# A change to a kernel

A Trainium2 kernel in raw Bass. Each change is traced through the code before it is run; then its result is given, and at the end why.

## The inputs

From the reference program:

~~~python
kernel_name = 'mk_adj_ffn_d1_adj_r2_bff4db'
_drawn_inputs = setup_inputs
def setup_inputs(seed: int=0):
    np.random.seed(seed)
    _w = jnp.asarray
    def _rec_inputs():
        import jax
        import jax.numpy as jnp
        _gk = jax.random.key(seed)
        x = -0.0002928 + 1 * jax.random.normal(jax.random.fold_in(_gk, 1), (64, 128, 128), jnp.float32)
        _w = (1.0 + jnp.arange(128, dtype=jnp.float32)) ** (-0.5)
        _w = _w / _w.mean()
        _pij = jnp.clip(0.03125 * _w[:, None] * _w[None, :], 0.0, 1.0)
        _a = jax.random.uniform(jax.random.fold_in(_gk, 2), (64, 128, 128)) < _pij
        adj = _a.astype(jnp.int32)
        return (x, adj)
    x, adj = _rec_inputs()
    def _L0_gnn_setup():
        import jax, jax.numpy as jnp
        import numpy as np
        ALPHA = 0.2
        NEG_BIG = -9000000000000000.0
        key = jax.random.key(seed)
        k1, k2, k3, k4 = jax.random.split(key, 4)
        B, N, Fin, Fout = (8, 1024, 128, 128)
        h = jax.random.normal(k1, (B, N, Fin), dtype=jnp.float32)
        adj = jax.random.randint(k2, (B, N, N), 0, 2, dtype=jnp.int32)
        gain = 1.414
        limW = gain * np.sqrt(6.0 / (Fin + Fout))
        W = jax.random.uniform(k3, (Fin, Fout), dtype=jnp.float32, minval=-limW, maxval=limW)
        lima = gain * np.sqrt(6.0 / (2 * Fout + 1))
        a = jax.random.uniform(k4, (2 * Fout, 1), dtype=jnp.float32, minval=-lima, maxval=lima)
        return {'h': h, 'adj': adj, 'W': W, 'a': a}
    _L0_gnn_all = _L0_gnn_setup()
    _L0_gnn_in = {k: v for k, v in _L0_gnn_all.items() if k in ('W', 'a')}
    del _L0_gnn_all
    def _L0_ffn_setup():
        import jax, jax.numpy as jnp
        import numpy as np
        D_MODEL = 128
        N_EXPERTS = 16
        HIDDEN = 256
        SCALE = 0.02
        key = jax.random.key(seed)
        ks = jax.random.split(key, 5)
        x = jax.random.normal(ks[0], (4, 4096, D_MODEL), dtype=jnp.float32)
        gate_w = jax.random.normal(ks[1], (D_MODEL, N_EXPERTS), dtype=jnp.float32) * SCALE
        gate_b = jnp.zeros((N_EXPERTS,), dtype=jnp.float32)
        w1 = jax.random.normal(ks[2], (N_EXPERTS, D_MODEL, HIDDEN), dtype=jnp.float32) * SCALE
        w2 = jax.random.normal(ks[3], (N_EXPERTS, D_MODEL, HIDDEN), dtype=jnp.float32) * SCALE
        w3 = jax.random.normal(ks[4], (N_EXPERTS, HIDDEN, D_MODEL), dtype=jnp.float32) * SCALE
        return {'x': x, 'gate_w': gate_w, 'gate_b': gate_b, 'w1': w1, 'w2': w2, 'w3': w3}
    _L0_ffn_all = _L0_ffn_setup()
    _L0_ffn_in = {k: v for k, v in _L0_ffn_all.items() if k in ('gate_w', 'gate_b', 'w1', 'w2', 'w3')}
    del _L0_ffn_all
    return {'x': x, 'adj': adj, 'L0_gnn_W': _L0_gnn_in['W'], 'L0_gnn_a': _L0_gnn_in['a'], 'L0_ffn_gate_w': _L0_ffn_in['gate_w'], 'L0_ffn_gate_b': _L0_ffn_in['gate_b'], 'L0_ffn_w1': _L0_ffn_in['w1'], 'L0_ffn_w2': _L0_ffn_in['w2'], 'L0_ffn_w3': _L0_ffn_in['w3']}
def setup_inputs(seed=0):
    import zlib
    import numpy as np
    out = dict(_drawn_inputs(seed))
    spreads = {'L0_ffn_gate_b': (0.0, 0.8)}
    factors = {'L0_ffn_gate_w': 8.0, 'L0_ffn_w1': 8.0, 'L0_ffn_w2': 8.0, 'L0_ffn_w3': 8.0}
    for name, (base, spread) in spreads.items():
        noise = np.random.default_rng([zlib.crc32(name.encode()), seed]).standard_normal(out[name].shape)
        drawn = base * np.exp(spread * noise) if base else spread * noise
        out[name] = jnp.asarray(drawn.astype(out[name].dtype))
    for name, factor in factors.items():
        out[name] = (out[name] * factor).astype(out[name].dtype)
    return out
~~~

## The kernel

This version passes the check below. Parts that the changes do not touch are left out, as marked.

~~~python
from contextlib import ExitStack
import concourse.bass as bass
from concourse import mybir
F32 = mybir.dt.float32
F16 = mybir.dt.float16
BF16 = mybir.dt.bfloat16
I32 = mybir.dt.int32
U32 = mybir.dt.uint32
ALU = mybir.AluOpType
ACT = mybir.ActivationFunctionType
AX_X = mybir.AxisListType.X
P = 128
EPS = 1e-5
ALPHA = 0.2
NEG_BIG = -9000000000000000.0
def gnn_moe_kernel(nc, x, adj, gnn_w, gnn_a, gate_w, gate_b, w1, w2, w3, out):
    B, N, D = x.shape
    E, _, H = w1.shape
    assert N == P and D == P and H == 2 * P and E == 16
    Q = 4
    GROUPS = B // Q
    TOKENS = B * N
    K = 2
    REGION = TOKENS + P
    assert REGION % P == 0
    NOWHERE = K * TOKENS
    ROW = D + 4
    U = 8
    TILES = -(-(K * TOKENS // P + E - 1) // U) * U
    COUNT_BASE = REGION // P
    rows_dram = nc.dram_tensor("dispatched_rows", [E * REGION + P, ROW], F32).ap()
    result_dram = nc.dram_tensor("expert_results", [K * TOKENS, D], F32).ap()
    ctx = ExitStack()
    with ctx:
        def sb(name, shape, dt):
            return ctx.enter_context(nc.sbuf_tensor(name, shape, dt))
        def sem(name):
            return ctx.enter_context(nc.semaphore(name))
        bank = [ctx.enter_context(nc.psum_tensor(f"bank{i}", [P, 512], F32)) for i in range(8)]
        hT_ps, z_ps, wh_ps, pT_ps, o_ps, h2T_ps, logit_ps, rank_ps = bank
        xT_ps, mlp_ps, gT_ps, y_ps = bank[0:2], bank[2:4], bank[4:6], bank[6:8]
        x_all = sb("x_all", [P, B * D], F32)
        w12 = sb("w12", [P, E * 2 * H], F32)
        w3s = sb("w3s", [P, E * 2 * D], F32)
        ident = sb("ident", [P, P], F32)
        ident_b = sb("ident_b", [P, P], BF16)
        before = sb("before", [P, P], F16)
        ones_h = sb("ones_h", [P, P], F16)
        ones_row = sb("ones_row", [1, P], F32)
        expert_no = sb("expert_no", [P, E], F32)
        dest_all = sb("dest_all", [P, K, B], I32)
        eps_col = sb("eps_col", [P, 1], F32)
        zero_rows = sb("zero_rows", [P, ROW], F32)
        tile_no = sb("tile_no", [P, U], F32)
        region_no = sb("region_no", [P, E], F32)
        gw = sb("gw", [P, D], F32)
# ... lines 57 to 59 left out
        wa_rep = sb("wa_rep", [P, 2, P], F32)
        gate_ws = sb("gate_ws", [P, E], F32)
        bias_row = sb("bias_row", [1, Q, E], F32)
        adj_s = sb("adj_s", [P, 2, Q * N], I32)
        mask = sb("mask", [P, 2, Q * N], BF16)
        x_stats = sb("x_stats", [P, Q, 6], F32)
        x2_stats = sb("x2_stats", [P, Q, 6], F32)
        mv = sb("mv", [P, 2 * Q, 2], F32)
        lnv = sb("lnv", [P, 2 * Q], F32)
        rs0 = sb("rs0", [P, 2 * Q], F32)
# ... lines 70 to 75 stand in the diff
        relu_z = sb("relu_z", [P, Q * N], F32)
        neg_e = sb("neg_e", [P, Q * N], F32)
        neg_max = sb("neg_max", [P, 2, Q], F32)
        prob = sb("prob", [P, Q * N], F32)
        row_sum = sb("row_sum", [P, 2, Q], F32)
        inv_sum = sb("inv_sum", [P, Q], F32)
        probT = sb("probT", [P, Q * N], F32)
        v1m = sb("v1m", [P, Q * D], F32)
        exp_v = sb("exp_v", [P, Q * D], F32)
        pre = sb("pre", [P, Q * D], F32)
        pay = sb("pay", [P, 2, K, Q, ROW], F32)
        h2T = sb("h2T", [P, Q * N], F32)
        logits = sb("logits", [P, Q, E], F32)
        top = sb("top", [P, Q, 8], F32)
        top_i = sb("top_i", [P, Q, 8], U32)
        gap = sb("gap", [P, B], F32)
        chosen = sb("chosen", [P, K, Q, E], F32)
        chosen_h = sb("chosen_h", [P, Q, E], F16)
# ... lines 94 to 102 left out
        end_i = sb("end_i", [P, E], I32)
# ... lines 104 to 116 left out
        rows = sb("rows", [P, U, ROW], F32)
        xT = sb("xT", [P, 2, P], F32)
# ... lines 119 to 122 left out
        S = 4
        res = sb("res", [P, S, K, Q * D], F32)
        X_STARTS = [0, 1, 3]
        X_COUNTS = [1, 2, GROUPS - 3]
        x_in = [sem(f"x_in{i}") for i in range(3)]
        small_in = sem("small_in")
        adj_in = [sem(f"adj_in{i}") for i in range(2)]
        w_in = sem("w_in")
        scattered = [sem(f"scattered{i}") for i in range(2)]
        filled = sem("filled")
        rows_in = [sem(f"rows_in{i}") for i in range(U)]
# ... lines 134 to 143 left out
        mask_done = sem("mask_done")
        stats_done = sem("stats_done")
        rs_done = sem("rs_done")
        h_done = sem("h_done")
        hT_done = sem("hT_done")
        hT_copied = sem("hT_copied")
        z_done = sem("z_done")
        wh_done = sem("wh_done")
        relu_done = sem("relu_done")
        wh_copied = sem("wh_copied")
        e_done = sem("e_done")
        prob_done = sem("prob_done")
        pT_done = sem("pT_done")
        pT_copied = sem("pT_copied")
        o_done = sem("o_done")
        v_done = sem("v_done")
        exp_done = sem("exp_done")
# ... lines 161 to 167 stand in the diff
        chosen_done = sem("chosen_done")
        rank_done = sem("rank_done")
        count_done = sem("count_done")
        pos_done = sem("pos_done")
# ... lines 172 to 177 stand in the diff
        inv_done = sem("inv_done")
        pre_done = sem("pre_done")
        logit_copied = sem("logit_copied")
        top_done = sem("top_done")
        top_i_done = sem("top_i_done")
        gap_done = sem("gap_done")
        each_chosen = sem("each_chosen")
        group_n_done = sem("group_n_done")
        rank_of_done = sem("rank_of_done")
        pos_f_done = sem("pos_f_done")
        total_done = sem("total_done")
        end_done = sem("end_done")
# ... lines 190 to 195 left out
        xT_done = sem("xT_done")
        xT_copied = sem("xT_copied")
        mlp_done = sem("mlp_done")
# ... lines 199 to 204 left out
        gated_done = sem("gated_done")
        both_done = sem("both_done")
        sum_done = sem("sum_done")
        def wait(eng, s, value):
            if not isinstance(value, int) or value > 0:
                eng.wait_ge(s, value)
        def wait_apart(eng, *counts):
            counts = [(s, n if isinstance(n, int) else eng.to_reg(n)) for s, n in counts]
            eng.wait_ge(pool_const, 2)
            for s, n in counts:
                wait(eng, s, n)
        def valid(n, end):
            return not isinstance(n, int) or 0 <= n < end
        def iterations(eng, body):
            for it in range(-1, 3):
                body(it, it % 2)
            with eng.Fori(0, (GROUPS - 4) // 2) as trip:
                body(trip * 2 + 3, 1)
                body(trip * 2 + 4, 0)
# ... lines 224 to 229 stand in the diff
            with eng.Fori(1, TILES // U - 1) as trip:
                for j in range(U):
                    body(trip, j)
# ... lines 233 to 236 left out
        def tile_at(trip, j, ahead):
            trip, j = trip + (j + ahead) // U, (j + ahead) % U
            return trip * U + j, trip, j
        def slot_sent(g, slot):
            return 8 * K * Q * (g - slot)
        def cols(t, g, n=Q * D):
            return t[:, bass.ds(g * n, n)]
        block = ctx.enter_context(nc.Block())
        @block.sync
        def _(sp):
# ... lines 247 to 269 left out
            sp.dma_start(gate_ws[:, :], gate_w).then_inc(small_in, 16)
            for q in range(Q):
                sp.dma_start(bias_row[:, q, :], gate_b.rearrange("(a e) -> a e", a=1)).then_inc(small_in, 16)
# ... lines 273 to 279 left out
                    load_adj(pair * 2 + s, s)
                    load_weights(pair * 2 + s)
            sp.wait_ge(pool_const, 1)
# ... lines 283 to 289 stand in the diff
                sp.wait_ge(s, 16 * K * Q * GROUPS // 2)
            sp.wait_ge(filled, 16 * (E + 1))
            sp.wait_ge(table_done, 1)
            def load_rows(trip, j):
                first = sp.value_load(table_r[j:j + 1, bass.ds(trip, 1)], min_val=0, max_val=E * REGION)
                wait(sp, y_out[j], trip * 16)
                sp.dma_start(rows[:, j, :], rows_dram[bass.ds(first, P), :]).then_inc(rows_in[j], 16)
# ... lines 297 to 301 left out
            for s in y_out:
                sp.wait_ge(s, 16 * TILES // U)
# ... lines 304 to 316 left out
        def _(pool):
# ... lines 318 to 328 left out
                           allow_small_or_imprecise_dtypes=True)
            nc.gpsimd.iota(dest_all[:, :, :], [[TOKENS, K], [N, B]], base=0, channel_multiplier=1)
            nc.gpsimd.iota(count[:, :], [[COUNT_BASE, E]], base=0, channel_multiplier=0,
# ... lines 332 to 339 stand in the diff
                            out=rows_dram, out_offset=bass.IndirectOffsetOnAxis(
                                ap=pos[:, slot, k, q:q + 1].bitcast(U32), axis=0),
                            in_=pay[:, slot, k, q, :], in_offset=None,
                        ).then_inc(scattered[slot], 16)
# ... lines 344 to 346 left out
            def send_y(trip, j):
                wait_apart(pool, (y_copied, trip * U + (j + 1)))
                nc.gpsimd.indirect_dma_start(
                    out=result_dram, out_offset=bass.IndirectOffsetOnAxis(
                        ap=rows[:, j, D:D + 1].bitcast(U32), axis=0),
                    in_=y[:, j, :], in_offset=None, bounds_check=NOWHERE - 1, oob_is_err=False,
                ).then_inc(y_out[j], 16)
# ... lines 354 to 359 stand in the diff
            pe.wait_ge(small_in, 16 * (3 + Q))
            nc.tensor.transpose(hT_ps[:, 0:P], gw[:, :], ident[:, :]).then_inc(gwT_done, 1)
            pe.wait_ge(gwT_copied, 1)
            pe.wait_ge(a_spread, 1)
            for k in range(2):
                last = nc.tensor.matmul(z_ps[:, k * P:(k + 1) * P], gwT[:, :], a_rep[:, k, :], start=True, stop=True)
# ... lines 366 to 371 stand in the diff
                    pe.wait_ge(wh_copied, g + 1)
                    wait(pe, v_done, g)
                    for q in range(Q):
                        last = nc.tensor.matmul(o_ps[:, q * D:(q + 1) * D], probT[:, q * N:(q + 1) * N],
                                                wh[:, 1 - s, q * D:(q + 1) * D], start=True, stop=True)
# ... lines 377 to 393 stand in the diff
                        last = nc.tensor.matmul(rank_ps[:, q * E:(q + 1) * E], ones_h[:, :], count[:, :],
                                                start=False, stop=False, skip_group_check=True)
                        for r in range(q):
                            last = nc.tensor.matmul(rank_ps[:, q * E:(q + 1) * E], ones_h[:, :], chosen_h[:, r, :],
# ... lines 398 to 444 stand in the diff
            nc.tensor.matmul(rank_ps[:, 0:E], ones_h[:, :], count[:, :], start=True, stop=True).then_inc(total_done, 1)
            pe.wait_ge(tab_done, 1)
            for k in range(2):
                last = nc.tensor.transpose(logit_ps[0:U, k * P:(k + 1) * P], tab3[:, k, :], ident[:, :])
            last.then_inc(tabT_done, 1)
# ... lines 450 to 460 stand in the diff
                    pe.wait_ge(xT_copied, n + 1)
# ... lines 462 to 467 stand in the diff
                    wait(pe, hidT_copied, n - 1)
                    for c in range(2):
# ... lines 470 to 472 left out
                n, tr, m = tile_at(trip, j, -2)
                if valid(n, TILES):
                    e = pe.value_load(table_e[m:m + 1, bass.ds(tr, 1)], min_val=0, max_val=E - 1)
                    pe.wait_ge(hidT_copied, n + 1)
                    wait(pe, y_copied, n - 1)
# ... lines 478 to 483 left out
        def _(act):
            act.wait_ge(gwT_done, 1)
# ... lines 486 to 492 stand in the diff
                    wait(act, o_done, g)
                    nc.scalar.activation(probT[:, :], pT_ps[:, :], ACT.Copy).then_inc(pT_copied, 1)
                g = it
                if valid(g, GROUPS):
# ... lines 497 to 502 stand in the diff
                    wait(act, x2_done, g)
                    nc.scalar.activation(exp_v[:, :], v1m[:, :], ACT.Exp, bias=ones_e[:, 0:1]).then_inc(exp_done, 1)
                g = it
                if valid(g, GROUPS):
# ... lines 507 to 514 stand in the diff
                    nc.scalar.activation(lnv[:, :], mv[:, :, 1], ACT.Ln, bias=eps_col[:, 0:1]).then_inc(ln_done, 1)
                    act.wait_ge(ln_done, n)
# ... lines 517 to 552 stand in the diff
                    wait(act, y_out[m], tr * 16)
                    nc.scalar.activation(y[:, m, :], y_ps[m % 2][:, 0:D], ACT.Copy).then_inc(y_copied, 1)
            tiles(act, tile)
            out_v = out.rearrange("b n f -> n b f")
            with act.Fori(0, GROUPS) as g:
                act.wait_ge(sum_done, g + 1)
                act.dma_start(out_v[:, bass.ds(g * Q, Q), :],
                              cols(x_all, g).rearrange("p (q f) -> p q f", q=Q)).then_inc(out_done, 16)
        @block.vector
        def _(dve):
# ... lines 563 to 568 left out
            nc.vector.memset(zero_rows[:, D:ROW].bitcast(I32), NOWHERE).then_inc(dve_const, 1)
# ... lines 570 to 576 left out
            def body(it, s):
                g = it
                if valid(g, GROUPS):
                    wait(dve, hT_done, g)
                    dve.wait_ge(rstd_done, g + 1)
                    for q in range(Q):
                        last = nc.vector.tensor_scalar(h[:, q * D:(q + 1) * D], x_all[:, bass.ds(g * (Q * D) + q * D, D)],
# ... lines 584 to 615 stand in the diff
                    dve.wait_ge(inv_done, g + 1)
                    wait(dve, exp_done, g)
                    nc.vector.tensor_tensor(v1m[:, :].rearrange("p (q d) -> p q d", q=Q),
# ... lines 619 to 627 stand in the diff
                    nc.vector.tensor_tensor(
                        rank_of[:, :, :, :],
                        rank_ps[:, 0:Q * E].rearrange("p (q e) -> p q e", q=Q).unsqueeze(1).to_broadcast([P, K, Q, E]),
                        chosen[:, :, :, :], ALU.mult).then_inc(rank_of_done, 1)
                    dve.wait_ge(group_n_done, g + 1)
# ... lines 633 to 707 stand in the diff
            nc.vector.scalar_tensor_tensor(cnt_i[:, :], rank_ps[:, 0:E], float(P - 1), region_no[:, :],
                                           ALU.add, ALU.subtract).then_inc(tab_step, 1)
# ... lines 710 to 741 left out
            nc.vector.tensor_tensor(gate[:, 1, :], exp_gap[:, :], gate[:, 0, :], ALU.mult).then_inc(gate_step, 1)
            def tile(trip, j):
                n, tr, m = tile_at(trip, j, 0)
                if valid(n, TILES):
                    dve.wait_ge(silu_done, n + 1)
                    wait(dve, hidT_done, n - 1)
                    nc.vector.tensor_tensor(hid[:, m % 2, :], silu[:, m % 2, :], mlp_ps[m % 2][:, H:2 * H], ALU.mult)\
                        .then_inc(hid_done, 1)
                n, tr, m = tile_at(trip, j, -1)
                if valid(n, TILES):
                    dve.wait_ge(hidT_done, n + 1)
                    wait(dve, y_done, n - 1)
# ... lines 754 to 773 stand in the diff
    import concourse.bacc as bacc
    from concourse.bass_utils import run_bass_kernel_spmd
# ... lines 776 to 786 left out
~~~

## The check

Each version is built for the chip and then run in the instruction-level simulator with its race detector on. The run must end, and the outputs must be finite and agree with the reference within bounds. A version can fail by a data race, a semaphore race, a deadlock, NaN or inf, wrong values, a read of memory that it has not written, or a refusal by the build. The simulator fills memory that was never written with NaN and refuses most reads of bytes that still belong to an earlier tile. The race detector takes semaphore waits and drains, with what follows from them, as order. Queue order serves between TensorE's matmuls and transposes, except in the row-tile case below; on another engine it does not order a compute instruction's write after an earlier compute instruction's read, whatever the distance. It also counts as data races, when nothing orders them, two engines on one PSUM bank and 32-partition quadrant, reads included; two matmuls from different row tiles of one tiling mode into one bank and quadrant; and two Pool instructions in which different Q7 cores both read or both write the same 16 partitions, the cores being counted from each operand's start partition. A wait on an engine's compute instruction covers its earlier compute instructions. Most reads of SBUF or PSUM bytes last written under another tensor's name are refused, padding included.

## Change 1, to the kernel above

~~~diff
--- before.py
+++ after.py
@@ -70,6 +70,7 @@
         rs1 = sb("rs1", [P, 2 * Q], F32)
         rs2 = sb("rs2", [P, 2 * Q], F32)
         rstd = sb("rstd", [P, 2 * Q], F32)
+        shift = sb("shift", [P, Q], F32)
         h = sb("h", [P, Q * D], F32)
         hT = sb("hT", [P, Q * N], F32)
         wh = sb("wh", [P, 2, Q * D], F32)
@@ -161,7 +162,6 @@
         x2_done = sem("x2_done")
         pay0_done = sem("pay0_done")
         pay1_done = sem("pay1_done")
-        dest_done = sem("dest_done")
         h2T_done = sem("h2T_done")
         h2T_copied = sem("h2T_copied")
         logit_done = sem("logit_done")
@@ -172,6 +172,7 @@
         ln_done = sem("ln_done")
         rs1_done = sem("rs1_done")
         rs2_done = sem("rs2_done")
+        r_done = sem("r_done")
         rstd_done = sem("rstd_done")
         x_stats_done = sem("x_stats_done")
         x2_stats_done = sem("x2_stats_done")
@@ -224,6 +225,7 @@
             for it in range(GROUPS - 1, GROUPS + 2):
                 body(it, it % 2)
         def tiles(eng, body):
+            body(-1, U - 2)
             body(-1, U - 1)
             for j in range(U):
                 body(0, j)
@@ -283,7 +285,7 @@
             sp.wait_ge(dve_const, 1)
             sp.dma_start(rows_dram[E * REGION:E * REGION + P, :], zero_rows[:, :]).then_inc(filled, 16)
             sp.wait_ge(end_done, 1)
-            with sp.Fori(0, E) as e:
+            with sp.Fori(0, E // 2) as e:
                 end = sp.value_load(end_i[0:1, bass.ds(e, 1)], min_val=0, max_val=E * REGION - P)
                 sp.dma_start(rows_dram[bass.ds(end, P), :], zero_rows[:, :]).then_inc(filled, 16)
             for s in scattered:
@@ -332,8 +334,7 @@
                            allow_small_or_imprecise_dtypes=True).then_inc(pool_const, 1)
             def scatter(g, slot):
                 wait_apart(pool, (pos_done, g + 1),
-                           (pay1_done, g + 1),
-                           (dest_done, g + 1))
+                           (pay1_done, g + 1))
                 for k in range(K):
                     for q in range(Q):
                         nc.gpsimd.indirect_dma_start(
@@ -354,6 +355,11 @@
             with pool.Fori(0, TILES // U) as trip:
                 for j in range(U):
                     send_y(trip, j)
+            with pool.Fori(0, GROUPS // S) as trip:
+                for s in range(S):
+                    pool.wait_ge(gated_done, trip * S + (s + 1))
+                    nc.gpsimd.tensor_tensor(res[:, s, 0, :], res[:, s, 0, :], res[:, s, 1, :], ALU.add)\
+                        .then_inc(both_done, 1)
         @block.tensor
         def _(pe):
             pe.wait_ge(pool_const, 2)
@@ -366,6 +372,27 @@
             last.then_inc(wa_done, 1)
             pe.wait_ge(wa_copied, 1)
             def body(it, s):
+                g = it
+                if valid(g, GROUPS):
+                    pe.wait_ge(h_done, g + 1)
+                    wait(pe, hT_copied, g)
+                    for q in range(Q):
+                        last = nc.tensor.transpose(hT_ps[:, q * N:(q + 1) * N], h[:, q * D:(q + 1) * D], ident[:, :])
+                    last.then_inc(hT_done, 1)
+                g = it - 1
+                if valid(g, GROUPS):
+                    pe.wait_ge(prob_done, g + 1)
+                    wait(pe, pT_copied, g)
+                    for q in range(Q):
+                        last = nc.tensor.transpose(pT_ps[:, q * N:(q + 1) * N], prob[:, q * N:(q + 1) * N], ident[:, :])
+                    last.then_inc(pT_done, 1)
+                g = it - 2
+                if valid(g, GROUPS):
+                    pe.wait_ge(pay0_done, g + 1)
+                    wait(pe, h2T_copied, g)
+                    for q in range(Q):
+                        last = nc.tensor.transpose(h2T_ps[:, q * N:(q + 1) * N], pay[:, s, 0, q, 0:D], ident[:, :])
+                    last.then_inc(h2T_done, 1)
                 g = it - 1
                 if valid(g, GROUPS):
                     pe.wait_ge(pT_copied, g + 1)
@@ -377,17 +404,38 @@
                     last.then_inc(o_done, 1)
                 g = it
                 if valid(g, GROUPS):
-                    pe.wait_ge(h_done, g + 1)
-                    wait(pe, hT_copied, g)
-                    for q in range(Q):
-                        last = nc.tensor.transpose(hT_ps[:, q * N:(q + 1) * N], h[:, q * D:(q + 1) * D], ident[:, :])
-                    last.then_inc(hT_done, 1)
+                    pe.wait_ge(hT_copied, g + 1)
+                    wait(pe, e_done, g)
+                    nc.tensor.matmul(z_ps[:, :], wa_rep[:, 1, :], hT[:, :], start=True, stop=False,
+                                     skip_group_check=True)
+                g = it - 2
+                if valid(g, GROUPS):
+                    pe.wait_ge(h2T_copied, g + 1)
+                    wait(pe, logit_copied, g)
+                    nc.tensor.matmul(logit_ps[:, 0:Q * E], ones_row[:, :], bias_row[:, :, :], start=True, stop=False,
+                                     skip_group_check=True)
+                    for q in range(Q):
+                        last = nc.tensor.matmul(logit_ps[:, q * E:(q + 1) * E], h2T[:, q * N:(q + 1) * N],
+                                                gate_ws[:, :], start=False, stop=(q == Q - 1), skip_group_check=True)
+                    last.then_inc(logit_done, 1)
+                g = it
+                if valid(g, GROUPS):
+                    pe.wait_ge(mask_done, g + 1)
+                    for q in range(Q):
+                        nc.tensor.matmul(z_ps[:, q * N:(q + 1) * N], hT[:, q * N:(q + 1) * N], wa_rep[:, 0, :],
+                                         start=False, stop=False, skip_group_check=True)
+                    nc.tensor.matmul(z_ps[:, :], ident_b[:, :], mask[:, s, :], start=False, stop=True,
+                                     skip_group_check=True).then_inc(z_done, 1)
+                    wait(pe, wh_copied, g)
+                    for q in range(Q):
+                        last = nc.tensor.matmul(wh_ps[:, q * D:(q + 1) * D], hT[:, q * N:(q + 1) * N], gw[:, :],
+                                                start=True, stop=True)
+                    last.then_inc(wh_done, 1)
                 g = it - 2
                 if valid(g, GROUPS):
                     pe.wait_ge(chosen_done, g + 1)
                     wait(pe, count_done, g)
-                    wait(pe, pos_done, g)
-                    every = rank_ps[:, 0:Q * E].rearrange("p (q e) -> p q e", q=Q)
+                    wait(pe, rank_of_done, g)
                     nc.tensor.matmul(rank_ps[:, 0:Q * E], before[:, :], chosen_h[:, :, :], start=True, stop=False,
                                      skip_group_check=True)
                     for q in range(Q):
@@ -398,47 +446,6 @@
                                                     start=False, stop=(q == Q - 1 and r == q - 1),
                                                     skip_group_check=True)
                     last.then_inc(rank_done, 1)
-                g = it
-                if valid(g, GROUPS):
-                    pe.wait_ge(hT_copied, g + 1)
-                    pe.wait_ge(mask_done, g + 1)
-                    wait(pe, e_done, g)
-                    nc.tensor.matmul(z_ps[:, :], wa_rep[:, 1, :], hT[:, :], start=True, stop=False,
-                                     skip_group_check=True)
-                    for q in range(Q):
-                        nc.tensor.matmul(z_ps[:, q * N:(q + 1) * N], hT[:, q * N:(q + 1) * N], wa_rep[:, 0, :],
-                                         start=False, stop=False, skip_group_check=True)
-                    nc.tensor.matmul(z_ps[:, :], ident_b[:, :], mask[:, s, :], start=False, stop=True,
-                                     skip_group_check=True).then_inc(z_done, 1)
-                    wait(pe, wh_copied, g)
-                    for q in range(Q):
-                        last = nc.tensor.matmul(wh_ps[:, q * D:(q + 1) * D], hT[:, q * N:(q + 1) * N], gw[:, :],
-                                                start=True, stop=True)
-                    last.then_inc(wh_done, 1)
-                g = it - 1
-                if valid(g, GROUPS):
-                    pe.wait_ge(pay0_done, g + 1)
-                    wait(pe, h2T_copied, g)
-                    for q in range(Q):
-                        last = nc.tensor.transpose(h2T_ps[:, q * N:(q + 1) * N], pay[:, 1 - s, 0, q, 0:D], ident[:, :])
-                    last.then_inc(h2T_done, 1)
-                g = it
-                if valid(g, GROUPS):
-                    pe.wait_ge(prob_done, g + 1)
-                    wait(pe, pT_copied, g)
-                    for q in range(Q):
-                        last = nc.tensor.transpose(pT_ps[:, q * N:(q + 1) * N], prob[:, q * N:(q + 1) * N], ident[:, :])
-                    last.then_inc(pT_done, 1)
-                g = it - 1
-                if valid(g, GROUPS):
-                    pe.wait_ge(h2T_copied, g + 1)
-                    wait(pe, chosen_done, g)
-                    nc.tensor.matmul(logit_ps[:, 0:Q * E], ones_row[:, :], bias_row[:, :, :], start=True, stop=False,
-                                     skip_group_check=True)
-                    for q in range(Q):
-                        last = nc.tensor.matmul(logit_ps[:, q * E:(q + 1) * E], h2T[:, q * N:(q + 1) * N],
-                                                gate_ws[:, :], start=False, stop=(q == Q - 1), skip_group_check=True)
-                    last.then_inc(logit_done, 1)
             iterations(pe, body)
             pe.wait_ge(count_done, GROUPS)
             pe.wait_ge(pos_done, GROUPS)
@@ -450,11 +457,6 @@
             pe.wait_ge(table_done, 1)
             pe.wait_ge(w_in, 48 * E)
             def tile(trip, j):
-                n, tr, m = tile_at(trip, j, 1)
-                if valid(n, TILES):
-                    pe.wait_ge(rows_in[m], tr * 16 + 16)
-                    wait(pe, xT_copied, n - 1)
-                    nc.tensor.transpose(xT_ps[m % 2][:, 0:P], rows[:, m, 0:D], ident[:, :]).then_inc(xT_done, 1)
                 n, tr, m = tile_at(trip, j, 0)
                 if valid(n, TILES):
                     e = pe.value_load(table_e[m:m + 1, bass.ds(tr, 1)], min_val=0, max_val=E - 1)
@@ -462,6 +464,11 @@
                     wait(pe, hid_done, n - 1)
                     nc.tensor.matmul(mlp_ps[m % 2][:, :], xT[:, m % 2, :], w12[:, bass.ds(e * (2 * H), 2 * H)],
                                      start=True, stop=True).then_inc(mlp_done, 1)
+                n, tr, m = tile_at(trip, j, 2)
+                if valid(n, TILES):
+                    pe.wait_ge(rows_in[m], tr * 16 + 16)
+                    wait(pe, xT_copied, n - 1)
+                    nc.tensor.transpose(xT_ps[m % 2][:, 0:P], rows[:, m, 0:D], ident[:, :]).then_inc(xT_done, 1)
                 n, tr, m = tile_at(trip, j, -1)
                 if valid(n, TILES):
                     pe.wait_ge(hid_done, n + 1)
@@ -486,7 +493,27 @@
             nc.scalar.activation(gwT[:, :], hT_ps[:, 0:P], ACT.Copy).then_inc(gwT_copied, 1)
             act.wait_ge(wa_done, 1)
             nc.scalar.activation(wa_rep[:, :, :], z_ps[:, 0:2 * P], ACT.Copy).then_inc(wa_copied, 1)
+            nc.scalar.preload_act_table_set("natural_log_exp_and_others")
             def body(it, s):
+                g = it - 1
+                if valid(g, GROUPS):
+                    act.wait_ge(e_done, g + 1)
+                    wait(act, pT_done, g)
+                    for q in range(Q):
+                        last = nc.scalar.activation(prob[:, q * N:(q + 1) * N], neg_e[:, q * N:(q + 1) * N], ACT.Exp,
+                                                    bias=neg_max[:, 1 - s, q:q + 1], scale=-1.0,
+                                                    accum_out=row_sum[:, 1 - s, q:q + 1])
+                    last.then_inc(prob_done, 1)
+                g = it - 2
+                if valid(g, GROUPS):
+                    counts = [(rstd_done, g + 3)]
+                    if not isinstance(g, int) or g >= 2:
+                        counts += [(scattered[s], slot_sent(g, s))]
+                    wait_apart(act, *counts)
+                    for q in range(Q):
+                        last = nc.scalar.activation(pay[:, s, 0, q, 0:D], x_all[:, bass.ds(g * (Q * D) + q * D, D)],
+                                                    ACT.Identity, bias=shift[:, q:q + 1], scale=rstd[:, q:q + 1])
+                    last.then_inc(pay0_done, 1)
                 g = it - 1
                 if valid(g, GROUPS):
                     act.wait_ge(pT_done, g + 1)
@@ -497,6 +524,11 @@
                     act.wait_ge(hT_done, g + 1)
                     wait(act, wh_done, g)
                     nc.scalar.activation(hT[:, :], hT_ps[:, :], ACT.Copy).then_inc(hT_copied, 1)
+                g = it - 2
+                if valid(g, GROUPS):
+                    act.wait_ge(h2T_done, g + 1)
+                    wait(act, logit_done, g)
+                    nc.scalar.activation(h2T[:, :], h2T_ps[:, :], ACT.Copy).then_inc(h2T_copied, 1)
                 g = it - 1
                 if valid(g, GROUPS):
                     act.wait_ge(v_done, g + 1)
@@ -507,8 +539,6 @@
                     act.wait_ge(z_done, g + 1)
                     wait(act, e_done, g)
                     nc.scalar.activation(relu_z[:, :], z_ps[:, :], ACT.Relu, scale=1 / ALPHA - 1).then_inc(relu_done, 1)
-                    act.wait_ge(wh_done, g + 1)
-                    nc.scalar.activation(wh[:, s, :], wh_ps[:, :], ACT.Copy, bias=-1.0).then_inc(wh_copied, 1)
                 if valid(it + 1, GROUPS) or valid(it - 1, GROUPS):
                     n = it + 2
                     act.wait_ge(stats_done, n)
@@ -517,36 +547,26 @@
                     nc.scalar.activation(rs0[:, :], lnv[:, :], ACT.Exp, scale=-0.5).then_inc(rs_done, 1)
                 g = it
                 if valid(g, GROUPS):
-                    act.wait_ge(e_done, g + 1)
-                    wait(act, pT_done, g)
-                    for q in range(Q):
-                        last = nc.scalar.activation(prob[:, q * N:(q + 1) * N], neg_e[:, q * N:(q + 1) * N], ACT.Exp,
-                                                    bias=neg_max[:, s, q:q + 1], scale=-1.0,
-                                                    accum_out=row_sum[:, s, q:q + 1])
-                    last.then_inc(prob_done, 1)
-                g = it - 1
-                if valid(g, GROUPS):
-                    act.wait_ge(h2T_done, g + 1)
-                    wait(act, logit_done, g)
-                    nc.scalar.activation(h2T[:, :], h2T_ps[:, :], ACT.Copy).then_inc(h2T_copied, 1)
-                    if not isinstance(g, int) or g >= 2:
-                        act.wait_ge(scattered[1 - s], slot_sent(g, 1 - s))
-                    nc.scalar.activation(pay[:, 1 - s, 1, :, 0:D], pay[:, 1 - s, 0, :, 0:D], ACT.Copy)\
-                        .then_inc(pay1_done, 1)
+                    act.wait_ge(wh_done, g + 1)
+                    nc.scalar.activation(wh[:, s, :], wh_ps[:, :], ACT.Copy, bias=-1.0).then_inc(wh_copied, 1)
             iterations(act, body)
+            act.wait_ge(end_done, 1)
+            with act.Fori(E // 2, E) as e:
+                end = act.value_load(end_i[0:1, bass.ds(e, 1)], min_val=0, max_val=E * REGION - P)
+                act.dma_start(rows_dram[bass.ds(end, P), :], zero_rows[:, :]).then_inc(filled, 16)
             act.wait_ge(gap_done, GROUPS)
             nc.scalar.activation(exp_gap[:, :], gap[:, :], ACT.Exp).then_inc(gap_exp, 1)
             def tile(trip, j):
-                n, tr, m = tile_at(trip, j, 1)
-                if valid(n, TILES):
-                    act.wait_ge(xT_done, n + 1)
-                    wait(act, mlp_done, n - 1)
-                    nc.scalar.activation(xT[:, m % 2, :], xT_ps[m % 2][:, 0:P], ACT.Copy).then_inc(xT_copied, 1)
                 n, tr, m = tile_at(trip, j, 0)
                 if valid(n, TILES):
                     act.wait_ge(mlp_done, n + 1)
                     wait(act, hid_done, n - 1)
                     nc.scalar.activation(silu[:, m % 2, :], mlp_ps[m % 2][:, 0:H], ACT.Silu).then_inc(silu_done, 1)
+                n, tr, m = tile_at(trip, j, 2)
+                if valid(n, TILES):
+                    act.wait_ge(xT_done, n + 1)
+                    wait(act, mlp_done, n - 1)
+                    nc.scalar.activation(xT[:, m % 2, :], xT_ps[m % 2][:, 0:P], ACT.Copy).then_inc(xT_copied, 1)
                 n, tr, m = tile_at(trip, j, -2)
                 if valid(n, TILES):
                     act.wait_ge(y_done, n + 1)
@@ -584,32 +604,32 @@
                                                        mv[:, Q + q, 0:1], rstd[:, Q + q:Q + q + 1],
                                                        ALU.subtract, ALU.mult)
                     last.then_inc(h_done, 1)
-                g = it - 2
-                if valid(g, GROUPS):
-                    dve.wait_ge(logit_done, g + 1)
-                    nc.vector.tensor_copy(logits[:, :, :], logit_ps[:, 0:Q * E]).then_inc(logit_copied, 1)
-                    wait_apart(dve, (logit_copied, g + 1))
-                    for q in range(Q):
-                        last = nc.vector.max(top[:, q, :], logits[:, q, :])
-                    last.then_inc(top_done, 1)
-                    wait_apart(dve, (top_done, g + 1))
-                    for q in range(Q):
-                        last = nc.vector.max_index(top_i[:, q, :], top[:, q, :], logits[:, q, :])
-                    last.then_inc(top_i_done, 1)
-                    nc.vector.tensor_tensor(gap[:, bass.ds(g * Q, Q)], top[:, :, 1], top[:, :, 0], ALU.subtract)\
-                        .then_inc(gap_done, 1)
-                    dve.wait_ge(top_i_done, g + 1)
-                    nc.vector.tensor_tensor(
-                        chosen[:, :, :, :],
-                        expert_no[:, :].unsqueeze(1).unsqueeze(1).to_broadcast([P, K, Q, E]),
-                        top_i[:, :, 0:K].rearrange("p q k -> p k q").unsqueeze(3).to_broadcast([P, K, Q, E]),
-                        ALU.is_equal).then_inc(each_chosen, 1)
-                    dve.wait_ge(each_chosen, g + 1)
-                    wait(dve, rank_done, g)
-                    nc.vector.tensor_tensor(chosen_h[:, :, :], chosen[:, 0, :, :], chosen[:, 1, :, :], ALU.add)\
-                        .then_inc(chosen_done, 1)
+                n = it + 1
+                if valid(n, GROUPS):
+                    for part, start in enumerate(X_STARTS):
+                        if isinstance(n, int) and n == start:
+                            dve.wait_ge(x_in[part], 16 * X_COUNTS[part])
+                    for q in range(Q):
+                        last = nc.vector.bn_stats(x_stats[:, q, :], x_all[:, bass.ds(n * (Q * D) + q * D, D)])
+                    last.then_inc(x_stats_done, 1)
+                    dve.wait_ge(adj_in[1 - s], (n - (1 - s)) * 8 + 16)
+                    wait(dve, z_done, n - 1)
+                    nc.vector.tensor_scalar(mask[:, 1 - s, :], adj_s[:, 1 - s, :], 0, NEG_BIG, ALU.is_le, ALU.mult)\
+                        .then_inc(mask_done, 1)
+                    wait_apart(dve, (x_stats_done, n + 1))
+                    for q in range(Q):
+                        last = nc.vector.bn_aggr(mv[:, Q + q, :], x_stats[:, q, :])
+                    if not valid(it - 1, GROUPS):
+                        last.then_inc(stats_done, 1)
+                g = it - 2
+                if valid(g, GROUPS):
+                    dve.wait_ge(pay0_done, g + 1)
+                    nc.vector.tensor_copy(pay[:, s, 1, :, 0:D], pay[:, s, 0, :, 0:D])
+                    nc.vector.tensor_copy(pay[:, s, :, :, D].bitcast(I32), dest_all[:, :, bass.ds(g * Q, Q)])\
+                        .then_inc(pay1_done, 1)
                 g = it - 1
                 if valid(g, GROUPS):
+                    xg = cols(x_all, g)
                     dve.wait_ge(prob_done, g + 1)
                     nc.vector.reciprocal(inv_sum[:, :], row_sum[:, 1 - s, :]).then_inc(inv_done, 1)
                     dve.wait_ge(o_done, g + 1)
@@ -619,9 +639,82 @@
                                             o_ps[:, :].rearrange("p (q d) -> p q d", q=Q),
                                             inv_sum[:, :].unsqueeze(2).to_broadcast([P, Q, D]),
                                             ALU.mult).then_inc(v_done, 1)
-                g = it - 2
-                if valid(g, GROUPS):
-                    dve.wait_ge(chosen_done, g + 1)
+                    dve.wait_ge(v_done, g + 1)
+                    nc.vector.scalar_tensor_tensor(pre[:, :], v1m[:, :], -1.0, xg, ALU.max, ALU.add).then_inc(pre_done, 1)
+                    dve.wait_ge(exp_done, g + 1)
+                    dve.wait_ge(pre_done, g + 1)
+                    nc.vector.scalar_tensor_tensor(xg, exp_v[:, :], 1.0, pre[:, :], ALU.min, ALU.add)\
+                        .then_inc(x2_done, 1)
+                    wait_apart(dve, (x2_done, g + 1))
+                    for q in range(Q):
+                        last = nc.vector.bn_stats(x2_stats[:, q, :], x_all[:, bass.ds(g * (Q * D) + q * D, D)])
+                    last.then_inc(x2_stats_done, 1)
+                g = it - 2
+                if valid(g, GROUPS):
+                    dve.wait_ge(logit_done, g + 1)
+                    nc.vector.tensor_copy(logits[:, :, :], logit_ps[:, 0:Q * E]).then_inc(logit_copied, 1)
+                g = it - 1
+                if valid(g, GROUPS):
+                    wait_apart(dve, (x2_stats_done, g + 1))
+                    for q in range(Q):
+                        last = nc.vector.bn_aggr(mv[:, q, :], x2_stats[:, q, :])
+                    last.then_inc(stats_done, 1)
+                g = it - 2
+                if valid(g, GROUPS):
+                    wait_apart(dve, (logit_copied, g + 1))
+                    for q in range(Q):
+                        last = nc.vector.max(top[:, q, :], logits[:, q, :])
+                    last.then_inc(top_done, 1)
+                g = it
+                if valid(g, GROUPS):
+                    wait_apart(dve, (relu_done, g + 1),
+                               (prob_done, g))
+                    for q in range(Q):
+                        last = nc.vector.tensor_tensor_reduce(
+                            neg_e[:, q * N:(q + 1) * N], z_ps[:, q * N:(q + 1) * N], relu_z[:, q * N:(q + 1) * N],
+                            -ALPHA, 3.0e38, ALU.add, ALU.min, neg_max[:, s, q:q + 1])
+                    last.then_inc(e_done, 1)
+                g = it - 2
+                if valid(g, GROUPS):
+                    wait_apart(dve, (top_done, g + 1))
+                    for q in range(Q):
+                        last = nc.vector.max_index(top_i[:, q, :], top[:, q, :], logits[:, q, :])
+                    last.then_inc(top_i_done, 1)
+                    nc.vector.tensor_tensor(gap[:, bass.ds(g * Q, Q)], top[:, :, 1], top[:, :, 0], ALU.subtract)\
+                        .then_inc(gap_done, 1)
+                newton = valid(it + 1, GROUPS) or valid(it - 1, GROUPS)
+                if newton:
+                    dve.wait_ge(rs_done, it + 2)
+                    nc.vector.scalar_tensor_tensor(rs1[:, :], mv[:, :, 1], EPS, rs0[:, :], ALU.add, ALU.mult)\
+                        .then_inc(rs1_done, 1)
+                g = it - 2
+                if valid(g, GROUPS):
+                    dve.wait_ge(top_i_done, g + 1)
+                    nc.vector.tensor_tensor(
+                        chosen[:, :, :, :],
+                        expert_no[:, :].unsqueeze(1).unsqueeze(1).to_broadcast([P, K, Q, E]),
+                        top_i[:, :, 0:K].rearrange("p q k -> p k q").unsqueeze(3).to_broadcast([P, K, Q, E]),
+                        ALU.is_equal).then_inc(each_chosen, 1)
+                if newton:
+                    dve.wait_ge(rs1_done, it + 2)
+                    nc.vector.scalar_tensor_tensor(rs2[:, :], rs1[:, :], -0.5, rs0[:, :], ALU.mult, ALU.mult)\
+                        .then_inc(rs2_done, 1)
+                g = it - 2
+                if valid(g, GROUPS):
+                    dve.wait_ge(each_chosen, g + 1)
+                    wait(dve, rank_done, g)
+                    nc.vector.tensor_tensor(chosen_h[:, :, :], chosen[:, 0, :, :], chosen[:, 1, :, :], ALU.add)\
+                        .then_inc(chosen_done, 1)
+                if newton:
+                    dve.wait_ge(rs2_done, it + 2)
+                    wait(dve, pay0_done, it - 1)
+                    nc.vector.scalar_tensor_tensor(rstd[:, :], rs2[:, :], 1.5, rs0[:, :], ALU.add, ALU.mult)\
+                        .then_inc(r_done, 1)
+                    dve.wait_ge(r_done, it + 2)
+                    nc.vector.scalar_tensor_tensor(shift[:, :], mv[:, 0:Q, 0], -1.0, rstd[:, 0:Q], ALU.mult, ALU.mult)\
+                        .then_inc(rstd_done, 1)
+                g = it - 2
+                if valid(g, GROUPS):
                     nc.vector.tensor_reduce(group_n[:, :], chosen_h[:, :, :].rearrange("p q e -> p e q"),
                                             AX_X, ALU.add).then_inc(group_n_done, 1)
                     dve.wait_ge(rank_done, g + 1)
@@ -633,75 +726,8 @@
                     nc.vector.tensor_tensor(count[:, :], count[:, :], group_n[:, :], ALU.add).then_inc(count_done, 1)
                     dve.wait_ge(rank_of_done, g + 1)
                     nc.vector.tensor_reduce(pos_f[:, :, :], rank_of[:, :, :, :], AX_X, ALU.add).then_inc(pos_f_done, 1)
-                    if not isinstance(g, int) or g >= 2:
-                        dve.wait_ge(scattered[s], slot_sent(g, s))
                     dve.wait_ge(pos_f_done, g + 1)
                     nc.vector.tensor_copy(pos[:, s, :, :], pos_f[:, :, :]).then_inc(pos_done, 1)
-                n = it + 1
-                if valid(n, GROUPS):
-                    for part, start in enumerate(X_STARTS):
-                        if isinstance(n, int) and n == start:
-                            dve.wait_ge(x_in[part], 16 * X_COUNTS[part])
-                    for q in range(Q):
-                        last = nc.vector.bn_stats(x_stats[:, q, :], x_all[:, bass.ds(n * (Q * D) + q * D, D)])
-                    last.then_inc(x_stats_done, 1)
-                    dve.wait_ge(adj_in[1 - s], (n - (1 - s)) * 8 + 16)
-                    wait(dve, z_done, n - 1)
-                    nc.vector.tensor_scalar(mask[:, 1 - s, :], adj_s[:, 1 - s, :], 0, NEG_BIG, ALU.is_le, ALU.mult)\
-                        .then_inc(mask_done, 1)
-                    wait_apart(dve, (x_stats_done, n + 1))
-                    for q in range(Q):
-                        last = nc.vector.bn_aggr(mv[:, Q + q, :], x_stats[:, q, :])
-                    if not valid(it - 1, GROUPS):
-                        last.then_inc(stats_done, 1)
-                g = it - 1
-                if valid(g, GROUPS):
-                    xg = cols(x_all, g)
-                    dve.wait_ge(v_done, g + 1)
-                    nc.vector.scalar_tensor_tensor(pre[:, :], v1m[:, :], -1.0, xg, ALU.max, ALU.add).then_inc(pre_done, 1)
-                    dve.wait_ge(exp_done, g + 1)
-                    dve.wait_ge(pre_done, g + 1)
-                    nc.vector.scalar_tensor_tensor(xg, exp_v[:, :], 1.0, pre[:, :], ALU.min, ALU.add)\
-                        .then_inc(x2_done, 1)
-                    wait_apart(dve, (x2_done, g + 1))
-                    for q in range(Q):
-                        last = nc.vector.bn_stats(x2_stats[:, q, :], x_all[:, bass.ds(g * (Q * D) + q * D, D)])
-                    last.then_inc(x2_stats_done, 1)
-                    wait_apart(dve, (x2_stats_done, g + 1))
-                    for q in range(Q):
-                        last = nc.vector.bn_aggr(mv[:, q, :], x2_stats[:, q, :])
-                    last.then_inc(stats_done, 1)
-                g = it
-                if valid(g, GROUPS):
-                    wait_apart(dve, (relu_done, g + 1),
-                               (prob_done, g))
-                    for q in range(Q):
-                        last = nc.vector.tensor_tensor_reduce(
-                            neg_e[:, q * N:(q + 1) * N], z_ps[:, q * N:(q + 1) * N], relu_z[:, q * N:(q + 1) * N],
-                            -ALPHA, 3.0e38, ALU.add, ALU.min, neg_max[:, s, q:q + 1])
-                    last.then_inc(e_done, 1)
-                if valid(it + 1, GROUPS) or valid(it - 1, GROUPS):
-                    n = it + 2
-                    dve.wait_ge(rs_done, n)
-                    nc.vector.scalar_tensor_tensor(rs1[:, :], mv[:, :, 1], EPS, rs0[:, :], ALU.add, ALU.mult)\
-                        .then_inc(rs1_done, 1)
-                    dve.wait_ge(rs1_done, n)
-                    nc.vector.scalar_tensor_tensor(rs2[:, :], rs1[:, :], -0.5, rs0[:, :], ALU.mult, ALU.mult)\
-                        .then_inc(rs2_done, 1)
-                    dve.wait_ge(rs2_done, n)
-                    nc.vector.scalar_tensor_tensor(rstd[:, :], rs2[:, :], 1.5, rs0[:, :], ALU.add, ALU.mult)\
-                        .then_inc(rstd_done, 1)
-                g = it - 1
-                if valid(g, GROUPS):
-                    if not isinstance(g, int) or g >= 2:
-                        dve.wait_ge(scattered[1 - s], slot_sent(g, 1 - s))
-                    nc.vector.tensor_copy(pay[:, 1 - s, :, :, D].bitcast(I32), dest_all[:, :, bass.ds(g * Q, Q)])\
-                        .then_inc(dest_done, 1)
-                    dve.wait_ge(rstd_done, it + 2)
-                    for q in range(Q):
-                        last = nc.vector.tensor_scalar(pay[:, 1 - s, 0, q, 0:D], x_all[:, bass.ds(g * (Q * D) + q * D, D)],
-                                                       mv[:, q, 0:1], rstd[:, q:q + 1], ALU.subtract, ALU.mult)
-                    last.then_inc(pay0_done, 1)
             iterations(dve, body)
             dve.wait_ge(total_done, 1)
             nc.vector.tensor_copy(end_i[:, :], rank_ps[:, 0:E]).then_inc(end_done, 1)
@@ -754,20 +780,24 @@
                     nc.vector.tensor_copy(hidT[:, m % 2, :], gT_ps[m % 2][:, 0:H]).then_inc(hidT_copied, 1)
             tiles(dve, tile)
             dve.wait_ge(gate_step, 3)
-            def add_results(trip, s):
+            def gate_results(trip, s):
                 g = trip * S + s
                 dve.wait_ge(res_in[s], trip * 32 + 32)
                 r = res[:, s, :, :].rearrange("p k (q d) -> p k q d", q=Q)
                 nc.vector.tensor_tensor(r, r, gate[:, :, bass.ds(g * Q, Q)].unsqueeze(3).to_broadcast([P, K, Q, D]),
                                         ALU.mult).then_inc(gated_done, 1)
-                dve.wait_ge(gated_done, g + 1)
-                nc.vector.tensor_tensor(res[:, s, 0, :], res[:, s, 0, :], res[:, s, 1, :], ALU.add)\
-                    .then_inc(both_done, 1)
+            def add_results(g, s):
                 dve.wait_ge(both_done, g + 1)
                 nc.vector.tensor_tensor(cols(x_all, g), cols(x_all, g), res[:, s, 0, :], ALU.add).then_inc(sum_done, 1)
-            with dve.Fori(0, GROUPS // S) as trip:
+            for s in range(S):
+                gate_results(0, s)
+                if s > 0:
+                    add_results(s - 1, s - 1)
+            with dve.Fori(1, GROUPS // S) as trip:
                 for s in range(S):
-                    add_results(trip, s)
+                    gate_results(trip, s)
+                    add_results(trip * S + (s - 1), (s - 1) % S)
+            add_results(GROUPS - 1, S - 1)
 _INS = ["x", "adj", "L0_gnn_W", "L0_gnn_a", "L0_ffn_gate_w", "L0_ffn_gate_b", "L0_ffn_w1", "L0_ffn_w2", "L0_ffn_w3"]
 def kernel(**inputs):
     import numpy as np
~~~

### Trace

1. Hunks in order.
   - `shift` [P, 4] F32 is added (16 B per partition).
   - `dest_done` goes and `r_done` comes.
   - `tiles` gains a start call `body(-1, U - 2)`.
   - SP fills only E // 2 region tails.
   - `scatter` drops its `dest_done` wait.
   - Pool takes over the `res` add, with `gated_done` and `both_done`.
   - The PE body is reordered: h2T and logits move to it - 2, prob transposes to it - 1, and rank waits on `rank_of_done`.
   - The PE tile transposes two tiles ahead.
   - ACT gets a table preload, prob at it - 1, pay0 from `shift` and `rstd`, and the other half of the fills. Its xT copy is two ahead.
   - The DVE body is interleaved. It copies pay1, computes `shift`, and loses the `chosen_done` wait and both `scattered` waits.
   - The result tail is split into `gate_results` and `add_results`.

2. Trip numbers. B = 64 and Q = 4, so GROUPS = 16. `iterations` gives it = -1..2, then a loop for 3..14, then `range(GROUPS - 1, GROUPS + 2)`, which is 15, 16, 17. In the loop g = it - 2 is 1..12 and it + 1 reaches 15, so the dynamic trips are in range.

3. Could the new order deadlock? In a middle trip, h(it) needs the earlier rstd, and PE transposes it. ACT's prob(it-1) needs the earlier e; PE transposes it and ACT copies it. PE's o follows, then DVE's v, ACT's exp and DVE's x2. ACT's pay0(it-2) needs `rstd_done` from the trip before and scatter(it-4). PE then does h2T, ACT copies, PE does logits. z needs mask(it), made one trip earlier, and hT. relu, e, stats, rs0, newton, chosen, rank and pos follow. Every wait points to an earlier trip or to an earlier item of this chain, so no cycle appears.

4. pay slot reuse. DVE's `scattered` waits are gone. ACT waits `scattered[s], slot_sent(g, s)`: for g = 3, s = 1 this is 64 * 2 = 128, eight DMAs of 16, all of scatter 1. DVE then waits `pay0_done, g + 1` before pay1, column D and `pos`. So the DVE writes follow the old scatter. Scatter g still needs `pay1_done`, raised on the column-D copy, and a wait on that covers the pay1 copy before it.

5. `rstd` and `shift`. Newton at trip it raises `rstd_done` to it + 2. Group g's values come at it = g + 1, hence g + 3, which is ACT's count. The next write waits `pay0_done, it - 1`: at it = 2 this is 1, group 0 at that trip. `dve.wait_ge(r_done, it + 2)` orders rstd before shift. The formula x * rstd - mean * rstd agrees with the old one, and scale and bias as [P, 1] operands are legal on ScalarE.

6. Is `mv[:, 0:Q, 0]` written before `shift` reads it at it = -1? The first x2 aggregate comes at it = 1. ACT's Ln already read `mv[:, :, 1]` there, so some initial write exists among the left-out DVE lines; whether it covers index 0 is not printed. It stays open and carries no verdict.

7. Same-engine writes after reads on DVE. `mv[:, Q + q]` is rewritten after h reads it, with `x_stats_done` waited in between, and bn_stats is later than h. `x2_stats` at it = 16 is rewritten after the `pay0_done` 15 wait, which itself needed `rstd_done` 17, later than the old reader. Both hold.

8. The removed `dve.wait_ge(chosen_done, g + 1)`. The old code waited it before reading `chosen_h` into `group_n`. The new order is:
   `nc.vector.tensor_tensor(chosen_h[:, :, :], ...).then_inc(chosen_done, 1)`, then `if newton:` rstd and shift, then `nc.vector.tensor_reduce(group_n[:, :], chosen_h ...)`.
   With newton, the rstd instruction follows chosen_h in DVE order and `r_done` is waited before shift, so that wait covers the chosen_h write. For it = 2..16 the read is ordered.

9. Does newton hold at each trip where g is valid? `newton = valid(it + 1, GROUPS) or valid(it - 1, GROUPS)`. At it = 16, valid(15) is true. At it = 17, valid(18, 16) and valid(16, 16) are both false, while g = 15 is valid. There the rstd block vanishes. The waits before the write are `each_chosen` 16 and `rank_done` 15, both met without chosen_h. After the write the next DVE instruction is the reduce, with no wait. `rank_done` 16, which would imply `chosen_done`, is waited only after the reduce is issued.

10. Does queue order suffice there? The Trainium skill's VectorE page states that the DRAIN does not make a same-engine read after write safe, and reports stale tails when the next op reads a tile just written without a semaphore. The detector takes only waits and drains as order outside TensorE. So the write of `chosen_h` and its read in `group_n` for group 15 are unordered.

11. Rank bank. PE writes `rank_ps` after `rank_of_done` g, and the only loop reader is rank_of. `count` is written after `group_n_done` and `rank_done`. Both close.

12. Tiles. `tile_at(-1, 6, 2)` gives tile 0 and `tile_at(-1, 7, 2)` tile 1. For tile 2, `xT_copied` 1 frees bank 0, and ACT waits `mlp_done` 1 before overwriting xT slot 0. The two-buffer depth suffices.

13. Fills. SP takes e = 0..7 and ACT 8..15, sharing `filled`. SP waits the whole 16 * 17, so no partial mixture can meet it. ACT's `end_done` wait covers DVE's earlier `zero_rows` memset.

14. Result tail. Pool adds after `gated_done`, DVE after `both_done`. At trip 1, s = 0 the add is g = 3, slot 3, matching. Pool operands are SBUF F32 over all partitions, each core on its own 16. The reload wait on `res` is left out.

15. Weighing. The `chosen_h` write and read at it = 17 have nothing between them on any schedule, so that fault is certain from printed lines. The unseen `mv` initialisation is only possible. The forecast is a data race on `chosen_h` in the last trip of the DVE body.

Verdict before the run: it fails with a data race (chance of passing: 6 in 100).

### Result

The version failed with a data race.

~~~text
RaceCondition: Single-core race (core 0)
READ(chosen_h) without proper synchronization with prior op WRITE(chosen_h) which is DVE instruction #910, but this READ is only synchronized with DVE instructions through #909.
Prior Instruction I-3719 : DVE TensorTensor wait:S[rank_done]>=15 out=[dt.float16@chosen_h_set:[[64, 128], [1, 64]]] in=[dt.float32@chosen_set:[[128, 128], [1, 64]], dt.float32@chosen_set+64:[[128, 128], [1, 64]]] op=AluOpType.add  update:S[chosen_done]++1
Current Instruction I-3720 : DVE TensorReduce out=[dt.float32@group_n_set:[[16, 128], [1, 16]]] in=[dt.float16@chosen_h_set:[[64, 128], [1, 16], [16, 4]]] op=AluOpType.add axis=AxisListType.X  update:S[group_n_done]++1
~~~

## Trying a fix

Steps 8 to 10 found it: DVE #910, I-3719, writes `chosen_h` after `rank_done` 15, and I-3720 reads it covered only through #909, at it = 17 without newton. The repair supplies the dropped `chosen_done` wait; placed before the reduce, it serves every trip.

~~~diff
--- before.py
+++ after.py
@@ -716,4 +716,5 @@
                 g = it - 2
                 if valid(g, GROUPS):
+                    dve.wait_ge(chosen_done, g + 1)
                     nc.vector.tensor_reduce(group_n[:, :], chosen_h[:, :, :].rearrange("p q e -> p e q"),
                                             AX_X, ALU.add).then_inc(group_n_done, 1)
~~~

`chosen_done` reaches g + 1 on the DVE write itself, so the wait orders that write before the reduce in every trip. It cannot deadlock, because the increment stands earlier in DVE order and needs no later DVE instruction. No count or space changes. What remains is a fault hidden behind this race, in the result tail or the shared fills; their printed waits appear sufficient, so a pass is likely. Chance of passing: 85 in 100.

The patched version passed the check.

The pass confirms that the restored wait orders the read after the write, and shows no further fault in the simulator; the patched version was not run on a chip. It cures the fault. At it = 2 to 16 it orders nothing that `r_done` did not; at 17 it gives up only the overlap that was the fault. The result tail also rests on a left-out reload wait. No hunk was tested alone.

## Why change 1 failed

By the check's terms, queue order on DVE does not order a read after a write; the Trainium skill's VectorE page agrees, with stale reads measured on trn2. `dve.wait_ge(chosen_done, g + 1)` protected these lines before the change. A chip is likely harmed too: the reduce takes q = 3 of each expert, the last 16 of 64 columns, early, and `group_n` feeds `count` and the region ends (not run).

The trace in hindsight. Steps 8 to 10 decided it and hold.

Step 6 left open whether `mv[:, 0:Q, 0]` is written first, resting on left-out lines; the patched version keeps that read, so the check accepts it.

To carry over. When removing a wait between two instructions of one engine leaves their order to a wait inside a conditional block, evaluate that condition at every trip in which both instructions run. The first and last trips are the likeliest to run the producer and the reader without the block between them.
